# A change to a kernel

A Trainium2 kernel in raw Bass. Each change is traced through the code before it is run; then its result is given, and at the end why.

## The inputs

From the reference program:

~~~python
kernel_name = 'mk_vit_tower_cls_d1_tok_img256_84b0ac'
~~~

The reference program's inputs, by name, type and shape:

~~~text
x: float32 [16, 512, 512, 1]
cls_tok: float32 [1, 1, 256]
L0_tok_pos_emb: float32 [4096, 64]
L0_tok_dense_w: float32 [256, 256]
L0_tok_dense_b: float32 [256]
L0_attn_W_Q: float32 [256, 256]
L0_attn_W_K: float32 [256, 256]
L0_attn_W_V: float32 [256, 256]
L0_ffn_router_w: float32 [8, 256]
L0_ffn_w1: float32 [8, 256, 256]
L0_ffn_b1: float32 [8, 256]
L0_ffn_w2: float32 [8, 256, 256]
L0_ffn_b2: float32 [8, 256]
~~~

## The kernel

This version passes the check below. Parts that the changes do not touch are left out, as marked.

~~~python
from contextlib import ExitStack
import numpy as np
import concourse.bass as bass
from concourse import mybir
F32 = mybir.dt.float32
F32R = mybir.dt.float32r
U32 = mybir.dt.uint32
I32 = mybir.dt.int32
BF16 = mybir.dt.bfloat16
ALU = mybir.AluOpType
ACT = mybir.ActivationFunctionType
AX = mybir.AxisListType
P = 128
IMG, PATCH = 512, 16
B = 16
D = 256
KC = D // P
S = (IMG // PATCH) ** 2
TILES = 4
W = TILES * P
NJ = S // W
NB = B * NJ
E = 8
GAMMA = 0.96875
DECAY = GAMMA ** P
EPS = 1e-5
TOKENS = B * (S + 1)
REC = D + 16
AT_SHARE, AT_ROW = D, D + E
REGION = TOKENS + W
DUMMY = E
NX = (2 * TOKENS + E * (W - 1)) // W
STEPS = 4
NX = -(-NX // STEPS) * STEPS
# ... lines 35 to 43 stand in the diff
    with top:
        def sem(name):
            return top.enter_context(nc.semaphore(name))
        def wait(eng, s, value):
            if not isinstance(value, int) or value > 0:
                eng.wait_ge(s, value)
        def sb(name, shape, dt=F32):
            return top.enter_context(nc.sbuf_tensor(name, shape, dt))
        pair = [top.enter_context(nc.psum_tensor(f"pair{n}", [P, 2, 512], F32)) for n in range(4)]
# ... lines 53 to 58 stand in the diff
        cls_scattered, pads_stored = sem("cls_scattered"), sem("pads_stored")
        arrivals = [(s, SCATTERS * B) for s in scattered] + [(cls_scattered, 32), (pads_stored, PADS)]
# ... lines 61 to 72 stand in the diff
            return ctx.enter_context(nc.sbuf_tensor(name, shape, dt))
        mask_sb = sb("mask_sb", [P, P])
        iota_sb = sb("iota_sb", [P, E])
        before_sb = sb("before_sb", [P, 2, P])
        before_bf = sb("before_bf", [P, 2, P], BF16)
        rows_sb = sb("rows_sb", [P, NJ, TILES])
# ... lines 79 to 81 left out
        numbers_sb = sb("numbers_sb", [P, NX])
# ... lines 83 to 141 left out
        fuller = sb("fuller", [P, E, MOST])
        blocks_of = sb("blocks_of", [P, E])
        blocks_to = sb("blocks_to", [P, E])
        ones = sb("ones", [P, E])
        past, past_blocks = (buf[:, 0, :, :].rearrange("p a n -> p (a n)")[:, 0:NX * E]
                             .rearrange("p (x e) -> p x e", e=E) for buf in (by_cos, by_sin))
# ... lines 148 to 153 stand in the diff
        s0 = sb("s0", [P, 1])
        loaded = sem("loaded")
        x_loaded, x_hi_done, x_lo_done = sem("x_loaded"), sem("pixels_hi_done"), sem("pixels_lo_done")
        dense_split = sem("dense_split")
        half_set = sem("half_set")
        qkv_split = sem("qkv_split")
# ... lines 160 to 181 left out
        place_steps = sem("place_steps")
        row_done, begun, pad_done = sem("row_done"), sem("begun"), sem("pad_done")
        table = sem("table")
        raw_loaded = sem("raw_loaded")
        cls_mm, cls_qkv, cls_state = sem("cls_mm"), sem("cls_qkv"), sem("cls_state")
        cls_score, split_hi = sem("cls_score"), sem("split_hi")
# ... lines 188 to 194 stand in the diff
            return (j + d) % NJ
        def image(i, j, d):
            return i + (j + d) // NJ
        def lives(i, j, d):
            return not isinstance(i, int) or 0 <= NJ * i + j + d < NB
        def own(i, j, d=0):
            return NJ * i + j + d + 1
# ... lines 202 to 223 left out
        def _(sp):
            for dst, src in ((ident_sb[:, :], ident), (mask_sb[:, :], mask), (iota_sb[:, :], iota),
                             (h0[:, 0, 0, :], cls_rows), (router_sb[:, :, :], router_fm),
                             (dense_sb[:, :, :], dense_w.rearrange("(k p) n -> p k n", p=P)),
                             (bias_sb[:, :], dense_b), (pos_sb[:, :, :], pos_fm),
                             (qkv_sb[:, 0, :, :], wq.rearrange("(k p) n -> p k n", p=P)),
                             (qkv_sb[:, 1, :, :], wk.rearrange("(k p) n -> p k n", p=P)),
# ... lines 231 to 237 stand in the diff
                wait(sp, x_hi_done, own(i, j, -1))
                wait(sp, x_lo_done, own(i, j, -1))
                sp.dma_start(x_sb[:, :, :], x_fm[bass.ds(NJ * i + j, 1)].rearrange("a p k t -> (a p) k t"))\
                    .then_inc(x_loaded, 16)
            def store_r(i, j):
                sp.wait_ge(r_done, both(i, j))
                sp.dma_start(out[bass.ds(i * (S + 1) + 1 + j * W, W)].rearrange("(c p) n -> p c n", p=P),
# ... lines 245 to 251 left out
            for b in range(NX - MIN_X):
                sp.dma_start(records[E * REGION + b * W:E * REGION + (b + 1) * W].rearrange("(p c) n -> p c n", p=P),
                             pad[:, :, :]).then_inc(pads_stored, 16)
            sp.dma_start(out[TOKENS:TOKENS + W].rearrange("(p c) n -> p c n", p=P), pad[:, :, 0:D]).then_inc(pads_stored, 16)
            for e in range(E):
                for m, w in enumerate((w1, w2)):
                    sp.dma_start(raw[:, e, m, :, :], w[e].rearrange("(k p) n -> p k n", p=P)).then_inc(raw_loaded, 16)
# ... lines 259 to 265 left out
            for e in range(E):
                end = nc.values_load(end_of[0:1, e:e + 1], engines=[sp.engine], min_val=e * REGION,
                                     max_val=e * REGION + TOKENS)
                sp.dma_start(records[bass.ds(end, W)].rearrange("(p c) n -> p c n", p=P), pad[:, :, :])\
# ... lines 270 to 275 left out
        def _(pe):
            def split_product(dst, x, w, x_stationary):
                passes = [(k, a, b) for k in range(KC) for a, b in ((0, 1), (1, 0), (0, 0))]
                for n, (k, a, b) in enumerate(passes):
                    lhs, rhs = (x[a](k), w[b](k)) if x_stationary else (w[b](k), x[a](k))
                    mm = pe.matmul(dst, lhs, rhs, start=(n == 0), stop=(n == len(passes) - 1))
                return mm
            def half_bank(buf, c, width=D):
                return buf[:, c // 2, (c % 2) * D:(c % 2) * D + width]
            def transpose_tiles(src, dst, ready, base, tiles, done):
                for k in range(KC):
                    for c in range(tiles):
                        if k == 0:
                            pe.wait_ge(ready, base + c + 1)
                        mm = pe.transpose(dst[:, k, c * P:(c + 1) * P], src[:, c, k * P:(k + 1) * P], ident_sb[:, :])
                    mm.then_inc(done, 1)
            def project(i, j):
# ... lines 293 to 295 left out
                for c in range(TILES):
                    x = [lambda k, half=half: half[:, k, c * P:(c + 1) * P] for half in (x_hi, x_lo)]
                    w = [lambda k, half=half: half[:, k, :] for half in (dense_hi, dense_lo)]
                    mm = split_product(half_bank(pair[0], c), x, w, True)
                    if c % 2:
                        mm.then_inc(h0_mm, 1)
# ... lines 302 to 304 left out
            def qkv(i, j):
# ... lines 306 to 308 left out
                for m, dst, done in ((1, pair[1], k_mm), (0, pair[0], q_mm)):
# ... lines 310 to 314 left out
                    for f in range(KC):
                        w = [lambda k, half=half: half[:, m, k, f * P:(f + 1) * P] for half in (qkv_hi, qkv_lo)]
                        split_product(dst[:, f, :], x, w, False).then_inc(done, 1)
                wait(pe, z_done, states_through(i, j, -1))
                for c in range(TILES):
                    x = [lambda k, half=half: half[:, k, c * P:(c + 1) * P] for half in (a_hi, a_lo)]
                    w = [lambda k, half=half: half[:, 2, k, :] for half in (qkv_hi, qkv_lo)]
                    mm = split_product(half_bank(pair[2], c), x, w, True)
                    if c % 2:
                        mm.then_inc(v_mm, 1)
            def scores(i, j):
                pe.wait_ge(rope_done, 2 * own(i, j))
                for c in range(TILES):
                    for k in range(KC):
                        mm = pe.matmul(pair[1][:, 0, c * P:(c + 1) * P], k_sb[:, k, c * P:(c + 1) * P],
                                       q_sb[:, j, k, c * P:(c + 1) * P], start=(k == 0), stop=(k == KC - 1))
                mm.then_inc(s_mm, 1)
                pe.wait_ge(v_done, 2 * own(i, j))
                for c in range(TILES):
                    for k in range(KC):
                        mm = pe.transpose(pair[2][:, c // 2, (c % 2) * D + k * P:(c % 2) * D + (k + 1) * P],
                                          k_sb[:, k, c * P:(c + 1) * P], ident_sb[:, :])
                    if c % 2:
                        mm.then_inc(kt_mm, 1)
            def state_steps(i, j):
                pe.wait_ge(p_done, own(i, j))
                pe.wait_ge(placed, both(i, j, -2))
                for c in state_tiles(j):
                    if c % 2 == 0:
                        pe.wait_ge(kt_done, 2 * own(i, j, -1) + 1 + c // 2)
                    for k in range(KC):
                        mm = pe.matmul(pair[1 + c // 2][:, c % 2, k * D:(k + 1) * D],
                                       kt_sb[:, c, k * P:(k + 1) * P], v_sb[:, j, c, :], start=True, stop=True)
                    mm.then_inc(dz_mm, 1)
            def retention(i, j):
                pe.wait_ge(p_done, own(i, j))
                for c in range(TILES):
# ... lines 352 to 356 left out
                    mm = pe.matmul(half_bank(pair[3], c), p_sb[:, c, :], v_sb[:, j, c, :], start=False, stop=True)
                    if c % 2:
                        mm.then_inc(o_mm, 1)
# ... lines 360 to 366 left out
            def logits(src, tiles):
                for c in range(tiles):
                    for k in range(KC):
                        mm = pe.matmul(pair[0][:, 0, c * E:(c + 1) * E], src[:, k, c * P:(c + 1) * P],
                                       router_sb[:, k, :], start=(k == 0), stop=(k == KC - 1))
                mm.then_inc(lg_mm, 1)
            def ranks(parts):
                dst = pair[1][:, 1, 0:(TILES + 1) * E]
                pe.matmul(dst[:, 0:TILES * E], before_bf[0:parts, 0, :],
                          taken[0:parts, :, :].rearrange("p c e -> p (c e)"), start=True, stop=False)
                for c in range(TILES - 1):
                    later = TILES - 1 - c
                    pe.matmul(dst[:, (c + 1) * E:TILES * E].rearrange("p (c e) -> p c e", e=E),
                              before_bf[0:parts, 1, :], taken[0:parts, c:c + 1, :].to_broadcast([parts, later, E]),
                              start=False, stop=(c == TILES - 2))
                for c in range(TILES):
                    mm = pe.matmul(dst[:, TILES * E:], before_bf[0:parts, 1, :], taken[0:parts, c, :],
                                   start=(c == 0), stop=(c == TILES - 1))
                mm.then_inc(rank_mm, 1)
            pe.wait_ge(loaded, LOADS)
            for c in range(S // P):
                for k in range(KC):
                    mm = pe.matmul(half_bank(pair[c // TILES], c % TILES), pos_sb[:, k, c * P:(c + 1) * P],
                                   dense_sb[:, k, :], start=(k == 0), stop=(k == KC - 1))
            mm.then_inc(posw_mm, 1)
# ... lines 392 to 395 left out
            for m in range(3):
                x = [lambda k, half=half: half[:, k, 0:P] for half in (a_hi, a_lo)]
                w = [lambda k, half=half: half[:, m, k, :] for half in (qkv_hi, qkv_lo)]
                mm = split_product(half_bank(pair[2], m), x, w, True)
            mm.then_inc(cls_mm, 1)
            pe.wait_ge(cls_qkv, 3)
            for k in range(KC):
                mm = pe.matmul(pair[3][:, 0, k * D:(k + 1) * D], k0[0:1, k * P:(k + 1) * P], v0[0:1, :],
                               start=True, stop=True)
            mm.then_inc(cls_mm, 1)
# ... lines 406 to 444 left out
        def _(act):
            def copy_banks(dst, src, need, count, done):
                for m in range(2):
                    act.wait_ge(need, count + m + 1)
                    act.activation(dst(m), src[:, m, :], ACT.Copy).then_inc(done, 1)
            def high_x(i, j):
# ... lines 451 to 453 left out
                act.activation(x_hi[:, :, :], x_sb[:, :, :], ACT.Copy).then_inc(x_hi_done, 1)
# ... lines 455 to 472 left out
            act.wait_ge(loaded, LOADS)
            act.activation(dense_hi[:, :, :], dense_sb, ACT.Copy).then_inc(dense_split, 1)
            for m in range(2):
                act.wait_ge(at_mm, m + 1)
                act.activation(a_hi[:, m, 0:P], pair[3][:, m, 0:P], ACT.Copy).then_inc(a_hi_done, 1)
            act.wait_ge(cls_mm, 1)
            act.activation(q0, pair[2][:, 0, 0:D], ACT.Copy).then_inc(cls_qkv, 1)
            act.activation(k0, pair[2][:, 0, D:2 * D], ACT.Copy).then_inc(cls_qkv, 1)
            act.activation(v0, pair[2][:, 1, 0:D], ACT.Copy).then_inc(cls_qkv, 1)
            act.wait_ge(cls_mm, 2)
            act.activation(z_sb[:, 0, :, :].rearrange("p k n -> p (k n)"), pair[3][:, 0, :], ACT.Copy)\
                .then_inc(cls_state, 1)
            for m in range(2):
                act.wait_ge(nt_mm, m + 1)
                act.activation(nt_sb[:, 1, m, 0:P], pair[0][:, m, 0:P], ACT.Copy).then_inc(nt_done, 1)
# ... lines 488 to 505 left out
        def _(dve):
            def take_moments(which, src, tiles, turn_no):
                for c in range(tiles):
                    ins = dve.bn_stats(stats[which][:, c, :], src[:, c, :])
                ins.then_inc(stats_done[which], 1)
                wait_apart(dve, stats_done[which], turn_no + 1)
                for c in range(tiles):
                    ins = dve.bn_aggr(moments[which][:, c, :], stats[which][:, c, :])
                ins.then_inc(moments_done[which], 1)
            def norm(which, src, dst, tiles, turn_no, free):
# ... lines 516 to 518 left out
                for c in range(tiles):
                    dve.tensor_scalar(dst[:, c, :], src[:, c, :], moments[which][:, c, 0:1], rstd[which][:, c:c + 1],
                                      ALU.subtract, ALU.mult).then_inc(normed[which], 1)
            def two_tiles(buf, m):
                return buf[:, 2 * m:2 * m + 2, :].rearrange("p c n -> p (c n)")
            def add_position(i, j):
                wait(dve, h1_done, 2 * both(i, j, -2))
                for m in range(2):
                    dve.wait_ge(h0_mm, 2 * own(i, j, -1) + m + 1)
                    dve.tensor_tensor(two_tiles(h0[:, j, :, :], m), pair[0][:, m, :],
                                      two_tiles(posw, 2 * j + m), ALU.add).then_inc(h0_done, 1)
# ... lines 530 to 534 left out
            def low_a(i, j):
                wait(dve, v_mm, 2 * own(i, j, -1))
                for m in range(2):
                    dve.wait_ge(a_hi_done, 2 * both(i, j, -1) + m + 1)
                    dve.tensor_tensor(a_lo[:, m, :], pair[3][:, m, :], a_hi[:, m, :].bitcast(F32), ALU.subtract)\
                        .then_inc(a_lo_done, 1)
            def rotate(i, j, m):
                src, mm, tables = ((pair[1], k_mm, 2), (pair[0], q_mm, 0))[m]
                wait(dve, rope_done, 2 * own(i, j, -1) - 1 + m)
                dve.wait_ge(mm, 2 * own(i, j))
                for dst, table in ((by_cos, tables), (by_sin, tables + 1)):
                    ins = dve.tensor_tensor(dst[:, m, :, :], src[:, :, :],
                                            rope_sb[:, table, j:j + 1, :].to_broadcast([P, 2, W]), ALU.mult)
                ins.then_inc(rope_mult, 1)
            def masked(i, j):
                dve.wait_ge(s_mm, own(i, j))
                wait(dve, o_mm, 2 * own(i, j, -1))
                dve.tensor_tensor(p_sb[:, :, :], pair[1][:, 0, :].rearrange("p (c n) -> p c n", c=TILES),
                                  mask_sb[:, :].unsqueeze(1).to_broadcast([P, TILES, P]), ALU.mult)\
                    .then_inc(p_done, 1)
            def states(i, j, tiles):
                for c in tiles:
# ... lines 557 to 560 left out
                    dve.scalar_tensor_tensor(z_sb[:, n + 1, :, :].rearrange("p k n -> p (k n)"),
                                             z_sb[:, n, :, :].rearrange("p k n -> p (k n)"), DECAY,
                                             pair[1 + c // 2][:, c % 2, :], ALU.mult, ALU.add).then_inc(z_done, 1)
            def after_retention(i, j):
                dve.wait_ge(r_done, both(i, j, -1))
                for m in range(2):
                    dve.wait_ge(o_mm, 2 * own(i, j, -1) + m + 1)
                    dve.tensor_tensor(two_tiles(h1, m), pair[3][:, m, :], two_tiles(h0[:, j, :, :], m), ALU.add)\
# ... lines 569 to 582 left out
            def router(tiles, turn_no, j):
# ... lines 584 to 586 left out
                def step(ins):
                    ins.then_inc(route, 1)
                    landed[0] = landed[0] + 1
                def steps_landed():
                    dve.wait_ge(route, landed[0])
                wait_apart(dve, lg_done, turn_no + 1)
                for c in range(tiles):
                    ins = dve.max(top8[:, c, :], lg[:, c, :])
                ins.then_inc(top_done, 1)
                dve.wait_ge(top_done, turn_no + 1)
                dve.tensor_tensor(below[:, T, :], lg[:, T, :], top8[:, T, 0:1].to_broadcast(shape), ALU.subtract)\
                    .then_inc(below_done, 1)
                for c in range(tiles):
                    ins = dve.max_index(idx8[:, c, :], top8[:, c, :], lg[:, c, :])
                ins.then_inc(idx_done, 1)
                dve.wait_ge(idx_done, turn_no + 1)
                step(dve.tensor_copy(idxf[:, T, :], idx8[:, T, 0:2]))
                steps_landed()
                experts = iota_sb[:, :].unsqueeze(1).to_broadcast(shape)
                step(dve.tensor_tensor(hit0[:, T, :], experts, idxf[:, T, 0:1].to_broadcast(shape), ALU.is_equal))
                step(dve.tensor_tensor(hit1[:, T, :], experts, idxf[:, T, 1:2].to_broadcast(shape), ALU.is_equal))
                dve.wait_ge(expo_done, turn_no + 1)
                step(dve.tensor_reduce(zsum[:, T], expo[:, T, :], AX.X, ALU.add))
                steps_landed()
                step(dve.reciprocal(zrec[:, T], zsum[:, T]))
                step(dve.tensor_tensor(hits[:, T, :], hit0[:, T, :], hit1[:, T, :], ALU.add))
                steps_landed()
                wait(dve, rank_mm, turn_no)
                step(dve.tensor_copy(taken[:, T, :], hits[:, T, :]))
                step(dve.tensor_tensor(prob[:, T, :], expo[:, T, :], zrec[:, T].unsqueeze(2).to_broadcast(shape),
                                       ALU.mult))
                steps_landed()
                step(dve.tensor_tensor(picked[:, T, :], prob[:, T, :], hits[:, T, :], ALU.mult))
                steps_landed()
                step(dve.tensor_reduce(psum2[:, T], picked[:, T, :], AX.X, ALU.add))
                steps_landed()
                step(dve.tensor_scalar(psum2[:, T], psum2[:, T], 1e-12, None, ALU.max))
                steps_landed()
                step(dve.reciprocal(prec2[:, T], psum2[:, T]))
                steps_landed()
                step(dve.tensor_tensor(rec[:, j, T, AT_SHARE:AT_SHARE + E], picked[:, T, :],
                                       prec2[:, T].unsqueeze(2).to_broadcast(shape), ALU.mult))
            def places(turn_no, j, buffer_free):
# ... lines 630 to 632 left out
                dve.tensor_tensor(place[:, :, :], ranked[:, 0:TILES, :],
                                  free[:, :].unsqueeze(1).to_broadcast([P, TILES, E]), ALU.add)\
                    .then_inc(place_steps, 1)
                dve.wait_ge(place_steps, base + 1)
                dve.tensor_tensor(free[:, :], ranked[:, TILES, :], free[:, :], ALU.add).then_inc(placed, 1)
                for n, hit in enumerate((hit0, hit1)):
                    dve.tensor_tensor(mine[:, n, :, :], place[:, :, :], hit[:, :, :], ALU.mult)\
                        .then_inc(place_steps, 1)
                dve.wait_ge(place_steps, base + 3)
                dve.tensor_reduce(minef[:, :, :], mine[:, :, :, :], AX.X, ALU.add).then_inc(place_steps, 1)
# ... lines 643 to 645 left out
            def output_rows(i, j):
                dve.wait_ge(place_steps, PLACE * both(i, j, -1))
                dve.tensor_copy(rec[:, j, :, AT_ROW:AT_ROW + 1].bitcast(U32), rows_sb[:, j, :].unsqueeze(2))\
                    .then_inc(row_done, 1)
                dve.wait_ge(row_done, 2 * own(i, j, -1) + 1)
                dve.tensor_scalar(rows_sb[:, j, :], rows_sb[:, j, :], float(S + 1), None, ALU.add).then_inc(row_done, 1)
            dve.memset(half[:, :], -0.5).then_inc(half_set, 1)
            dve.wait_ge(loaded, LOADS)
# ... lines 654 to 656 left out
            dve.tensor_tensor(dense_lo[:, :, :], dense_sb, dense_hi[:, :, :].bitcast(F32), ALU.subtract)\
# ... lines 658 to 667 left out
            dve.tensor_copy(pad[:, :, AT_ROW:AT_ROW + 1].bitcast(U32),
                            pad_row_sb[:, :].unsqueeze(2)).then_inc(pad_done, 1)
# ... lines 670 to 672 left out
            for c in range(S // P):
                ins = dve.tensor_tensor(posw[:, c, :], pair[c // 4][:, (c // 2) % 2, (c % 2) * D:(c % 2) * D + D],
                                        bias_sb[:, :], ALU.add)
            ins.then_inc(posw_done, 1)
            for m in range(2):
                dve.wait_ge(a_hi_done, m + 1)
                dve.tensor_tensor(a_lo[:, m, 0:P], pair[3][:, m, 0:P], a_hi[:, m, 0:P].bitcast(F32), ALU.subtract)\
                    .then_inc(a_lo_done, 1)
            dve.wait_ge(cls_qkv, 3)
            dve.tensor_tensor(qk0, q0, k0, ALU.mult).then_inc(cls_score, 1)
            dve.wait_ge(cls_score, 1)
            dve.tensor_reduce(s0[:, :], qk0, AX.X, ALU.add).then_inc(cls_score, 1)
            dve.wait_ge(cls_score, 2)
            dve.scalar_tensor_tensor(h1[:, 0, :], v0, s0[:, 0:1], h0[:, 0, 0, :], ALU.mult, ALU.add)\
# ... lines 687 to 731 left out
            def step(ins):
                ins.then_inc(table, 1)
                made[0] += 1
            def steps_landed():
                dve.wait_ge(table, made[0])
            def by_expert(buf, n):
                return buf[:, :].unsqueeze(1).to_broadcast([P, n, E])
            dve.wait_ge(placed, NB + 1)
            dve.wait_ge(rope_done, 2 * NB)
            step(dve.tensor_tensor(count[:, :], free[:, :], starts_sb[:, :], ALU.subtract))
            step(dve.tensor_copy(end_of[:, :], free[:, :]))
            steps_landed()
            step(dve.tensor_tensor(fuller[:, :, :], count[:, :].unsqueeze(2).to_broadcast([P, E, MOST]),
                                   steps_sb[:, :].unsqueeze(1).to_broadcast([P, E, MOST]), ALU.is_gt))
            steps_landed()
            step(dve.tensor_reduce(blocks_of[:, :], fuller[:, :, :], AX.X, ALU.add))
            steps_landed()
            step(dve.tensor_tensor_scan(blocks_to[:, :], ones[:, :], blocks_of[:, :], 0.0, ALU.mult, ALU.add))
            steps_landed()
            step(dve.tensor_tensor(past[:, :, :], numbers_sb[:, :].unsqueeze(2).to_broadcast([P, NX, E]),
                                   by_expert(blocks_to, NX), ALU.is_ge))
            steps_landed()
            step(dve.tensor_reduce(expert_f[:, :], past[:, :, :], AX.X, ALU.add))
            step(dve.tensor_tensor(past_blocks[:, :, :], past[:, :, :], by_expert(blocks_of, NX), ALU.mult))
            steps_landed()
            step(dve.tensor_reduce(skipped[:, :], past_blocks[:, :, :], AX.X, ALU.add))
            steps_landed()
            step(dve.tensor_tensor(skipped[:, :], numbers_sb[:, :], skipped[:, :], ALU.subtract))
            steps_landed()
            step(dve.tensor_scalar(skipped[:, :], skipped[:, :], float(W), None, ALU.mult))
            steps_landed()
# ... lines 763 to 769 stand in the diff
        @block.gpsimd
        def _(pool):
            def inverse_deviation(which, tiles, turn_no):
                wait_apart(pool, moments_done[which], turn_no + 1)
                pool.tensor_scalar(var_eps[which][:, 0:tiles], moments[which][:, 0:tiles, 1], EPS, None, ALU.add)\
# ... lines 775 to 778 left out
            def low_x(i, j):
                pool.wait_ge(x_hi_done, own(i, j))
                wait(pool, h0_mm, 2 * own(i, j, -1))
                pool.tensor_tensor(x_lo[:, :, :], x_sb[:, :, :], x_hi[:, :, :].bitcast(F32), ALU.subtract)\
                    .then_inc(x_lo_done, 1)
            def rotate(i, j, m):
                if m == 1:
                    wait(pool, o_mm, 2 * own(i, j, -2))
                    dst = q_sb[:, j, :, :]
                else:
                    wait(pool, kt_mm, 2 * own(i, j, -1))
                    dst = k_sb[:, :, :]
                pool.wait_ge(rope_mult, 2 * own(i, j, -1) + m + 1)
                pool.tensor_tensor(dst[:, 0, :], by_cos[:, m, 0, :], by_sin[:, m, 1, :], ALU.subtract)
                pool.tensor_tensor(dst[:, 1, :], by_cos[:, m, 1, :], by_sin[:, m, 0, :], ALU.add)\
                    .then_inc(rope_done, 1)
            def residual(i, j):
# ... lines 796 to 799 left out
                pool.tensor_tensor(r_sb[:, j, :, :], h1[:, :, :], rec[:, j, :, 0:D], ALU.add).then_inc(r_done, 1)
            def scatter(i, j, tiles):
                wait_apart(pool, row_done, 2 * own(i, j, -1) + 1)
                for c in tiles:
                    for n in range(2):
                        pool.indirect_dma_start(records, bass.IndirectOffsetOnAxis(ap=place_of[:, j, n, c:c + 1], axis=0),
# ... lines 806 to 809 left out
            pool.wait_ge(loaded, LOADS)
            whole = "p m k n -> p (m k n)"
            pool.tensor_scalar(qkv_hi[:, :, :, :].rearrange(whole), qkv_sb[:, :, :, :].rearrange(whole), 1.0, 0.0,
                               ALU.mult, ALU.add).then_inc(split_hi, 1)
            pool.wait_ge(split_hi, 1)
            pool.tensor_tensor(qkv_lo[:, :, :, :].rearrange(whole), qkv_sb[:, :, :, :].rearrange(whole),
                               qkv_hi[:, :, :, :].rearrange(whole).bitcast(F32), ALU.subtract).then_inc(qkv_split, 1)
            inverse_deviation(1, 1, 0)
            pool.wait_ge(normed[1], 1)
            pool.tensor_tensor(r_sb[:, 1, 0, :], h1[:, 0, :], rec[:, 1, 0, 0:D], ALU.add).then_inc(r_done, 1)
            pool.wait_ge(place_steps, PLACE)
            for n in range(2):
                pool.indirect_dma_start(records, bass.IndirectOffsetOnAxis(ap=place_of[0:B, 1, n, 0:1], axis=0),
# ... lines 823 to 825 left out
            def turn(i, j):
# ... lines 827 to 835 left out
                if lives(i, j, -1):
                    residual(image(i, j, -1), parity(j, -1))
                if lives(i, j, -2):
                    scatter(image(i, j, -2), j, range(TILES // 2))
                if lives(i, j, 2):
# ... lines 841 to 847 stand in the diff
            return ctx.enter_context(nc.sbuf_tensor(name, shape, dt))
# ... lines 849 to 882 stand in the diff
            half = m * SIDE + KC * D
            eng.wait_ge(w_hi_done, n + 1)
            return eng.tensor_tensor(every[:, e, half:half + KC * D], raw[:, e, m, :, :].rearrange("p k n -> p (k n)"),
                                     every[:, e, m * SIDE:half].bitcast(F32), ALU.subtract)
        def own(i, j, d=0):
            return STEPS * i + j + d + 1
        def lives(i, j, d):
            return not isinstance(i, int) or 0 <= STEPS * i + j + d < NX
        def at(i, j, d):
            return i + (j + d) // STEPS, (j + d) % STEPS
        def schedule(eng, turn):
            for j in range(STEPS):
                turn(0, j)
            with eng.Fori(1, NX // STEPS - 1) as i:
                for j in range(STEPS):
                    turn(i, j)
            for j in range(STEPS):
                turn(NX // STEPS - 1, j)
        block = ctx.enter_context(nc.Block())
        @block.sync
        def _(sp):
            def load(i, j):
                wait(sp, t_mm, 2 * own(i, j, -STEPS))
                wait(sp, share_here, own(i, j, -STEPS))
                first = nc.values_load(record_of[0:1, bass.ds(STEPS * i + j, 1)], engines=[sp.engine], min_val=0,
# ... lines 908 to 915 stand in the diff
            for j in range(STEPS):
                load(0, j)
            def turn(i, j):
                if lives(i, j, STEPS):
                    load(*at(i, j, STEPS))
            schedule(sp, turn)
            for j in range(STEPS):
                sp.wait_ge(added[j], ADDS * (NX // STEPS))
        @block.tensor
        def _(pe):
            def transposes(i, j):
# ... lines 927 to 929 left out
                for k in range(KC):
                    for c in range(TILES):
                        mm = pe.transpose(pair[0][:, k, c * P:(c + 1) * P], x_in[:, j, c, k * P:(k + 1) * P],
                                          ident_sb[:, :])
                    mm.then_inc(t_mm, 1)
            def first(i, j):
# ... lines 936 to 941 left out
                for f in range(KC):
                    n = 0
                    for k in range(KC):
                        for h, x in ((1, x_hi), (0, x_lo), (0, x_hi)):
                            mm = pe.matmul(pair[1 + 2 * o][:, f, :], w[:, h, k, f * P:(f + 1) * P], x[:, k, :],
                                           start=(n == 0), stop=(n == 3 * KC - 1))
                            n += 1
                    mm.then_inc(h_mm, 1)
            def second(i, j):
                o = j % 2
# ... lines 952 to 968 stand in the diff
            pe.wait_ge(w_lo_done, 2 * E - POOLS)
# ... lines 970 to 977 stand in the diff
                if lives(i, j, 2):
                    transposes(*at(i, j, 2))
                second(i, j)
            schedule(pe, turn)
        @block.scalar
        def _(act):
            def high_x(i, j):
                for k in range(KC):
                    wait(act, h_mm, 2 * own(i, j, -1))
                    act.wait_ge(t_mm, 2 * own(i, j, -1) + k + 1)
                    act.activation(x_hi[:, k, :], pair[0][:, k, :], ACT.Copy).then_inc(x_hi_done, 1)
# ... lines 989 to 993 left out
                    act.wait_ge(h_mm, 2 * own(i, j, -1) + f + 1)
                    act.activation(g[:, o, f, :], pair[1 + 2 * o][:, f, :], ACT.Gelu, bias=bias[:, o, f:f + 1])\
                        .then_inc(gelu_done, 1)
            def high_g(i, j):
                o = j % 2
# ... lines 999 to 1010 stand in the diff
            high_g(0, 0)
            def turn(i, j):
                if lives(i, j, 1):
# ... lines 1014 to 1022 stand in the diff
                return nc.values_load(expert_of[0:1, bass.ds(STEPS * i + j, 1)], engines=[dve.engine], min_val=0,
                                      max_val=E - 1)
            def low_x(i, j):
                for k in range(KC):
                    dve.wait_ge(x_hi_done, 2 * own(i, j, -1) + k + 1)
                    dve.tensor_tensor(x_lo[:, k, :], pair[0][:, k, :], x_hi[:, k, :].bitcast(F32), ALU.subtract)\
                        .then_inc(x_lo_done, 1)
            def take_w1(i, j):
                e = expert(i, j)
                wait(dve, gelu_done, 2 * own(i, j, -2))
                dve.sem_inc(apart, 1)
                dve.tensor_copy(w1_sb[:, j % 2, :], every[:, bass.ds(e, 1), 0:SIDE].rearrange("p a n -> p (a n)"))
                dve.tensor_copy(bias[:, j % 2, :], b1_sb[:, bass.ds(e, 1), :].rearrange("p a n -> p (a n)"))\
# ... lines 1036 to 1044 stand in the diff
                o = j % 2
# ... lines 1046 to 1093 stand in the diff
                        out, bass.IndirectOffsetOnAxis(ap=row_of[:, j, c:c + 1], axis=0),
                        y_sb[:, j % 2, c, :], None, compute_op=ALU.add).then_inc(added[j], 16)
# ... lines 1096 to 1102 stand in the diff
def _tables():
    inv_freq = (np.float32(1.0) / np.float32(10000.0) ** (np.arange(0, D, 2, dtype=np.float32) / np.float32(D)))
    angle = (inv_freq[:, None] * np.arange(1, S + 1, dtype=np.float32)[None, :]).astype(np.float64)
    at = np.arange(S) % P
    grow, fall = GAMMA ** (at + 1.0), GAMMA ** (P - 1.0 - at)
    rope = np.stack([np.cos(angle) * grow, np.sin(angle) * grow, np.cos(angle) * fall, np.sin(angle) * fall], axis=1)
    j, i = np.arange(P)[:, None], np.arange(P)[None, :]
    mask = np.where(j <= i, GAMMA ** -float(P), 0.0)
    t = np.arange(P)
    f32 = np.float32
    return {
        "rope": rope.reshape(P, 4, NJ, W).astype(np.float32),
        "mask": mask.astype(np.float32),
        "ident": np.eye(P, dtype=np.float32),
        "iota": np.broadcast_to(np.arange(E, dtype=np.float32), (P, E)),
        "before": np.stack([t[:, None] < t[None, :], np.ones((P, P))], axis=1).astype(f32),
        "rows": (1 + np.arange(NJ)[:, None] * W + np.arange(TILES)[None, :] * P + t[:, None, None]).astype(f32),
        "cls_row": ((t % B) * (S + 1)).astype(f32)[:, None],
        "pad_row": (TOKENS + np.arange(W).reshape(P, TILES)).astype(f32),
# ... lines 1122 to 1128 stand in the diff
    import concourse.bacc as _bacc
    from concourse import mybir as _mybir
    from concourse.bass_utils import run_bass_kernel_spmd as _run
    a = {k: _np.asarray(v) for k, v in inputs.items()}
    halves = _np.concatenate([_np.arange(0, D, 2), _np.arange(1, D, 2)])
    x = _patches(a["x"].reshape(B, IMG, IMG)).reshape(B, KC, P, NJ, W).transpose(0, 3, 2, 1, 4).reshape(NB, P, KC, W)
    g = IMG // 8
    pos = a["L0_tok_pos_emb"].reshape(g, g, 8, 8).transpose(0, 2, 1, 3).reshape(1, IMG, IMG)
    given = {
# ... lines 1138 to 1140 left out
        "dense_b": _np.broadcast_to(a["L0_tok_dense_b"], (P, D)),
        "cls_rows": _np.broadcast_to(a["cls_tok"].reshape(1, D), (P, D)),
        "wq": a["L0_attn_W_Q"][:, halves],
        "wk": a["L0_attn_W_K"][:, halves],
        "wv": a["L0_attn_W_V"],
        "router_fm": a["L0_ffn_router_w"].T.reshape(KC, P, E).transpose(1, 0, 2),
# ... lines 1147 to 1153 stand in the diff
    arrays, args = {}, {}
    for name in _INS:
        v = _np.ascontiguousarray(given[name])
        arrays[name] = v
        args[name] = nc.dram_tensor(name, v.shape, _mybir.dt.from_np(v.dtype), kind="ExternalInput").ap()
    out = nc.dram_tensor("out", (TOKENS + W, D), _mybir.dt.float32, kind="ExternalOutput").ap()
# ... lines 1160 to 1162 left out
~~~

## The check

Each version is built for the chip and then run in the instruction-level simulator with its race detector on. The run must end, and the outputs must be finite and agree with the reference within bounds. A version can fail by a data race, a semaphore race, a deadlock, NaN or inf, wrong values, a read of memory that it has not written, or a refusal by the build. The simulator fills memory that was never written with NaN and refuses most reads of bytes that still belong to an earlier tile.

## Change 1, to the kernel above

~~~diff
--- before.py
+++ after.py
@@ -35,9 +35,10 @@
 MIN_X = -(-2 * TOKENS // W)
 MOST = -(-TOKENS // W)
 SCATTERS = 16 * 2 * TILES
+ADDS = 16 * TILES
 PADS = 16 * (NX - MIN_X + 1 + E)
 def vit_kernel(nc, x_fm, pos_fm, dense_w, dense_b, cls_rows, wq, wk, wv, router_fm, w1, b1_fm, w2, b2,
-               rope, mask, ident, iota, before, rows, cls_row, pad_row, starts, steps, numbers, hi_lo, out):
+               rope, mask, ident, iota, before, rows, cls_row, pad_row, starts, steps, numbers, adds_before, out):
     assert NX - MOST > 0
     records = nc.dram_tensor("records", [E * REGION + NX * W, REC], F32, kind="Internal").ap()
     top = ExitStack()
@@ -53,6 +54,7 @@
         raw = sb("raw", [P, E, 2, KC, D])
         expert_of = sb("expert_of", [P, NX], I32)
         record_of = sb("record_of", [P, NX], I32)
+        adds_due = sb("adds_due", [P, NX], I32)
         pad = sb("pad", [P, TILES, REC])
         ident_sb = sb("ident_sb", [P, P])
         scattered = [sem(f"scattered{j}") for j in range(NJ)]
@@ -61,12 +63,12 @@
         phase1(nc, sem, wait, pair, raw, expert_of, record_of, pad, ident_sb, scattered, cls_scattered, pads_stored,
                records, x_fm, pos_fm, dense_w, dense_b, cls_rows,
                wq, wk, wv, router_fm, w1, w2, rope, mask, ident, iota, before, rows, cls_row, pad_row, starts, steps,
-               numbers, out)
-        phase2(nc, sem, wait, pair, raw, expert_of, record_of, ident_sb, arrivals, records, b1_fm, b2, hi_lo, out)
+               numbers, adds_before, adds_due, out)
+        phase2(nc, sem, wait, pair, raw, expert_of, record_of, adds_due, ident_sb, arrivals, records, b1_fm, b2, out)
 def phase1(nc, sem, wait, pair, raw, expert_of, record_of, pad, ident_sb, scattered, cls_scattered, pads_stored,
            records, x_fm, pos_fm, dense_w, dense_b, cls_rows,
            wq, wk, wv, router_fm, w1, w2, rope, mask, ident, iota, before, rows, cls_row, pad_row, starts, steps,
-           numbers, out):
+           numbers, adds_before, adds_due, out):
     ctx = ExitStack()
     with ctx:
         def sb(name, shape, dt=F32):
@@ -148,6 +150,9 @@
         expert_f = sb("expert_f", [P, NX])
         skipped = sb("skipped", [P, NX])
         real_expert = sb("real_expert", [P, NX])
+        stays = sb("stays", [P, NX])
+        added_less = sb("added_less", [P, NX])
+        adds_before_sb = sb("adds_before_sb", [P, NX])
         record_f = sb("record_f", [P, NX])
         end_of = sb("end_of", [P, E], I32)
         q0, k0, v0, qk0 = (by_sin[:, 0, n // 2, n % 2 * D:(n % 2 + 1) * D] for n in range(4))
@@ -188,7 +193,7 @@
         r_stored = [sem(f"r_stored{j}") for j in range(NJ)]
         cls_stored = sem("cls_stored")
         apart = sem("apart")
-        LOADS = 20 * 16
+        LOADS = 21 * 16
         ROUTE = 13
         PLACE = 5
         def parity(j, d):
@@ -231,7 +236,7 @@
                              (qkv_sb[:, 2, :, :], wv.rearrange("(k p) n -> p k n", p=P)),
                              (before_sb[:, :, :], before), (rows_sb[:, :, :], rows), (cls_row_sb[:, :], cls_row),
                              (pad_row_sb[:, :], pad_row), (steps_sb[:, :], steps), (numbers_sb[:, :], numbers),
-                             (starts_sb[:, :], starts),
+                             (starts_sb[:, :], starts), (adds_before_sb[:, :], adds_before),
                              (rope_sb[:, 0:2, :, :], rope[:, 0:2]), (rope_sb[:, 2:4, :, :], rope[:, 2:4])):
                 sp.dma_start(dst, src).then_inc(loaded, 16)
             def load_x(i, j):
@@ -763,7 +768,17 @@
             step(dve.scalar_tensor_tensor(record_f[:, :], expert_f[:, :], float(REGION), skipped[:, :], ALU.mult,
                                           ALU.add))
             step(dve.tensor_scalar(real_expert[:, :], expert_f[:, :], float(E - 1), None, ALU.min))
-            steps_landed()
+            step(dve.tensor_tensor(stays[:, 1:], expert_f[:, 1:], expert_f[:, :NX - 1], ALU.is_equal))
+            step(dve.tensor_scalar(added_less[:, :], adds_before_sb[:, :], 1.0, None, ALU.subtract))
+            steps_landed()
+            step(dve.tensor_tensor(past[:, :, 0], real_expert[:, :], expert_f[:, :], ALU.is_equal))
+            step(dve.tensor_tensor(stays[:, 1:], stays[:, 1:], added_less[:, 1:], ALU.mult))
+            steps_landed()
+            step(dve.tensor_tensor(stays[:, 1:], stays[:, 1:], past[:, 1:, 0], ALU.mult))
+            steps_landed()
+            step(dve.tensor_tensor(stays[:, 1:], adds_before_sb[:, 1:], stays[:, 1:], ALU.subtract))
+            steps_landed()
+            step(dve.tensor_copy(adds_due[:, 1:], stays[:, 1:]))
             step(dve.tensor_copy(record_of[:, :], record_f[:, :]))
             step(dve.tensor_copy(expert_of[:, :], real_expert[:, :]))
             steps_landed()
@@ -841,7 +856,8 @@
                     low_x(image(i, j, 2), j)
             schedule(pool, turn)
             scatter(B - 1, NJ - 1, range(TILES // 2, TILES))
-def phase2(nc, sem, wait, pair, raw, expert_of, record_of, ident_sb, arrivals, records, b1_fm, b2, hi_lo, out):
+def phase2(nc, sem, wait, pair, raw, expert_of, record_of, adds_due, ident_sb, arrivals, records, b1_fm,
+           b2, out):
     ctx = ExitStack()
     with ctx:
         def sb(name, shape, dt=F32):
@@ -849,34 +865,29 @@
         SIDE = 2 * KC * D
         every = sb("every", [P, E, 2 * SIDE], F32R)
         b1_sb = sb("b1_sb", [P, E, KC])
-        b2_sb = sb("b2_sb", [2, E, D])
-        b2_hi = sb("b2_hi", [2, E, D], F32R)
-        b2_part = sb("b2_part", [2, E, D])
-        b2_rows = sb("b2_rows", [2, E, D], F32R)
-        hi_lo_sb = sb("hi_lo_sb", [2, 2])
-        ones_row = sb("ones_row", [2, P], F32R)
+        b2_sb = sb("b2_sb", [P, E, D])
         w1_sb = sb("w1_sb", [P, 2, SIDE], F32R)
         bias = sb("bias", [P, 2, KC])
-        share = sb("share", [P, 2, TILES])
+        out_bias = sb("out_bias", [P, STEPS, D])
+        share = sb("share", [P, STEPS, TILES])
         row_of = sb("row_of", [P, STEPS, TILES], U32)
         x_in = sb("x_in", [P, STEPS, TILES, REC])
         x_hi = sb("x_hi", [P, KC, W], F32R)
         x_lo = sb("x_lo", [P, KC, W], F32R)
         g = raw[:, 0:2, :, :, :].rearrange("p o k a n -> p o k (a n)")
         y_sb = raw[:, 2:4, :, :, :].rearrange("p o m k n -> p o (m k) n")
+        y_full = sb("y_full", [P, TILES, D])
         g_hi = sb("g_hi", [P, 2, KC, W], F32R)
         g_lo = sb("g_lo", [P, 2, KC, W], F32R)
         apart = sem("apart_p2")
-        small_in, w_hi_done, b2_steps = sem("small_in"), sem("w_hi_done"), sem("b2_steps")
+        small_in, w_hi_done = sem("small_in"), sem("w_hi_done")
         w_lo_done, w_lo_pool = sem("w_lo_done"), sem("w_lo_pool")
-        ones_set = sem("ones_set")
         x_loaded = [sem(f"records_in{n}") for n in range(STEPS)]
         t_mm, x_hi_done, x_lo_done = sem("t_mm"), sem("x_hi_done"), sem("x_lo_done")
         w1_here, share_here = sem("w1_here"), sem("share_here")
         h_mm, gelu_done, g_hi_done, g_lo_done = sem("h_mm"), sem("gelu_done"), sem("g_hi_done"), sem("g_lo_done")
-        y_mm, y_done = sem("y_mm"), sem("y_done")
+        y_mm, y_full_done, y_done = sem("y_mm"), sem("y_full_done"), sem("y_done")
         added = [sem(f"added{n}") for n in range(STEPS)]
-        ADDS = 16 * TILES
         POOLS = 5
         def w_lo(eng, n):
             e, m = n // 2, n % 2
@@ -908,8 +919,7 @@
                                        max_val=E * REGION + (NX - 1) * W)
                 sp.dma_start(x_in[:, j, :, :], records[bass.ds(first, W)].rearrange("(p c) n -> p c n", p=P))\
                     .then_inc(x_loaded[j], 16)
-            for dst, src in ((b2_sb[0:1, :, :], b2.unsqueeze(0)), (b2_sb[1:2, :, :], b2.unsqueeze(0)),
-                             (hi_lo_sb[:, :], hi_lo), (b1_sb[:, :, :], b1_fm)):
+            for dst, src in ((b2_sb[:, :, :], b2), (b1_sb[:, :, :], b1_fm)):
                 sp.dma_start(dst, src).then_inc(small_in, 16)
             for s, count in arrivals:
                 sp.wait_ge(s, count)
@@ -952,17 +962,15 @@
                 e = nc.values_load(expert_of[0:1, bass.ds(STEPS * i + j, 1)], engines=[pe.engine], min_val=0,
                                    max_val=E - 1)
                 pe.wait_ge(g_lo_done, own(i, j))
-                wait(pe, y_done, own(i, j, -1))
+                wait(pe, y_full_done, own(i, j, -1))
                 for c in range(TILES):
                     dst = pair[2][:, c // 2, (c % 2) * D:(c % 2) * D + D]
-                    pe.matmul(dst, ones_row[:, :], b2_rows[:, bass.ds(e, 1), :].rearrange("p a n -> p (a n)"),
-                              start=True, stop=False)
                     n = 0
                     for k in range(KC):
                         for x, h in ((g_hi, 1), (g_lo, 0), (g_hi, 0)):
                             part = SIDE + (h * KC + k) * D
                             w = every[:, bass.ds(e, 1), part:part + D].rearrange("p a n -> p (a n)")
-                            mm = pe.matmul(dst, x[:, o, k, c * P:(c + 1) * P], w, start=False, stop=(n == 3 * KC - 1))
+                            mm = pe.matmul(dst, x[:, o, k, c * P:(c + 1) * P], w, start=(n == 0), stop=(n == 3 * KC - 1))
                             n += 1
                 mm.then_inc(y_mm, 1)
             transposes(0, 0)
@@ -970,8 +978,6 @@
             pe.wait_ge(w_lo_pool, POOLS)
             first(0, 0)
             transposes(0, 1)
-            pe.wait_ge(b2_steps, 3)
-            pe.wait_ge(ones_set, 1)
             def turn(i, j):
                 if lives(i, j, 1):
                     first(*at(i, j, 1))
@@ -999,12 +1005,18 @@
                 wait(act, y_mm, own(i, j, -2))
                 act.wait_ge(gelu_done, 2 * own(i, j))
                 act.activation(g_hi[:, o, :, :], g[:, o, :, :], ACT.Copy).then_inc(g_hi_done, 1)
+            def weigh(i, j):
+                act.wait_ge(share_here, own(i, j))
+                act.wait_ge(y_full_done, own(i, j))
+                ii, jj = at(i, j, -2)
+                wait(act, added[jj], ADDS * (ii + 1))
+                for c in range(TILES):
+                    ins = act.activation(y_sb[:, j % 2, c, :], y_full[:, c, :], ACT.Copy, scale=share[:, j, c:c + 1])
+                ins.then_inc(y_done, 1)
             for e in range(E):
                 for m in range(2):
                     act.activation(every[:, e, m * SIDE:m * SIDE + KC * D],
                                    raw[:, e, m, :, :].rearrange("p k n -> p (k n)"), ACT.Copy).then_inc(w_hi_done, 1)
-            act.wait_ge(small_in, 16 * 4)
-            act.activation(b2_hi[:, :, :], b2_sb[:, :, :], ACT.Copy).then_inc(b2_steps, 1)
             high_x(0, 0)
             gelu(0, 0)
             high_x(0, 1)
@@ -1014,9 +1026,12 @@
                     gelu(*at(i, j, 1))
                 if lives(i, j, 2):
                     high_x(*at(i, j, 2))
+                if lives(i, j, -1):
+                    weigh(*at(i, j, -1))
                 if lives(i, j, 1):
                     high_g(*at(i, j, 1))
             schedule(act, turn)
+            weigh(NX // STEPS - 1, STEPS - 1)
         @block.vector
         def _(dve):
             def expert(i, j):
@@ -1036,9 +1051,11 @@
                     .then_inc(w1_here, 1)
             def take_share(i, j):
                 e = expert(i, j)
-                wait(dve, y_done, own(i, j, -2))
+                wait(dve, y_done, own(i, j, -STEPS))
+                wait(dve, added[j], ADDS * i)
                 dve.sem_inc(apart, 1)
-                dve.tensor_copy(share[:, j % 2, :].unsqueeze(2), x_in[:, j, :, bass.ds(AT_SHARE + e, 1)])
+                dve.tensor_copy(out_bias[:, j, :], b2_sb[:, bass.ds(e, 1), :].rearrange("p a n -> p (a n)"))
+                dve.tensor_copy(share[:, j, :].unsqueeze(2), x_in[:, j, :, bass.ds(AT_SHARE + e, 1)])
                 dve.tensor_copy(row_of[:, j, :].unsqueeze(2), x_in[:, j, :, AT_ROW:AT_ROW + 1].bitcast(U32))\
                     .then_inc(share_here, 1)
             def low_g(i, j):
@@ -1046,48 +1063,44 @@
                 dve.wait_ge(g_hi_done, own(i, j))
                 dve.tensor_tensor(g_lo[:, o, :, :], g[:, o, :, :], g_hi[:, o, :, :].bitcast(F32), ALU.subtract)\
                     .then_inc(g_lo_done, 1)
-            def weigh(i, j):
+            def add_b2(i, j):
                 dve.wait_ge(share_here, own(i, j))
                 dve.wait_ge(y_mm, own(i, j))
-                ii, jj = at(i, j, -2)
-                wait(dve, added[jj], ADDS * (ii + 1))
-                for c in range(TILES):
-                    ins = dve.tensor_scalar(y_sb[:, j % 2, c, :], pair[2][:, c // 2, (c % 2) * D:(c % 2) * D + D],
-                                            share[:, j % 2, c:c + 1], None, ALU.mult)
-                ins.then_inc(y_done, 1)
-            dve.memset(ones_row[:, :].bitcast(F32), 1.0).then_inc(ones_set, 1)
+                wait(dve, y_done, own(i, j, -1))
+                dve.tensor_tensor(y_full[:, :, :], pair[2][:, :, :].rearrange("p b (c n) -> p (b c) n", n=D),
+                                  out_bias[:, j:j + 1, :].to_broadcast([P, TILES, D]), ALU.add)\
+                    .then_inc(y_full_done, 1)
             for n in range(POOLS, 2 * E):
                 w_lo(dve, n).then_inc(w_lo_done, 1)
             low_x(0, 0)
-            dve.wait_ge(small_in, 16 * 4)
+            dve.wait_ge(small_in, 16 * 2)
             dve.wait_ge(w_lo_done, 2 * E - POOLS)
             dve.wait_ge(w_lo_pool, POOLS)
             take_w1(0, 0)
             take_share(0, 0)
-            dve.tensor_scalar(b2_part[:, :, :], b2_sb[:, :, :], hi_lo_sb[:, 0:1], None, ALU.mult).then_inc(b2_steps, 1)
-            dve.wait_ge(b2_steps, 2)
-            dve.scalar_tensor_tensor(b2_rows[:, :, :], b2_hi[:, :, :].bitcast(F32), hi_lo_sb[:, 1:2], b2_part[:, :, :],
-                                     ALU.mult, ALU.add).then_inc(b2_steps, 1)
             take_w1(0, 1)
             low_x(0, 1)
-            low_g(0, 0)
             def turn(i, j):
+                if lives(i, j, -1):
+                    add_b2(*at(i, j, -1))
+                low_g(i, j)
                 if lives(i, j, 2):
                     take_w1(*at(i, j, 2))
                     low_x(*at(i, j, 2))
                 if lives(i, j, 1):
                     take_share(*at(i, j, 1))
-                    low_g(*at(i, j, 1))
-                weigh(i, j)
             schedule(dve, turn)
+            add_b2(NX // STEPS - 1, STEPS - 1)
         @block.gpsimd
         def _(pool):
             for n in range(POOLS):
                 w_lo(pool, n).then_inc(w_lo_pool, 1)
             def turn(i, j):
                 pool.wait_ge(y_done, own(i, j))
-                ii, jj = at(i, j, -1)
-                wait(pool, added[jj], ADDS * (ii + 1))
+                if lives(i, j, -1):
+                    due = nc.values_load(adds_due[0:1, bass.ds(STEPS * i + j, 1)], engines=[pool.engine], min_val=1,
+                                         max_val=ADDS * (NX // STEPS))
+                    pool.wait_ge(added[(j - 1) % STEPS], due)
                 pool.sem_inc(apart, 1)
                 for c in range(TILES):
                     pool.indirect_dma_start(
@@ -1096,7 +1109,7 @@
             schedule(pool, turn)
 _INS = ("x_fm", "pos_fm", "dense_w", "dense_b", "cls_rows", "wq", "wk", "wv", "router_fm", "w1", "b1_fm", "w2",
         "b2", "rope", "mask", "ident", "iota", "before", "rows", "cls_row", "pad_row", "starts", "steps", "numbers",
-        "hi_lo")
+        "adds_before")
 def _patches(img):
     n, g = img.shape[0], IMG // PATCH
     return img.reshape(n, g, PATCH, g, PATCH).transpose(0, 2, 4, 1, 3).reshape(n, D, S)
@@ -1122,7 +1135,7 @@
         "starts": np.broadcast_to(np.arange(E, dtype=f32) * REGION, (P, E)),
         "steps": np.broadcast_to(np.arange(MOST, dtype=f32) * W, (P, MOST)),
         "numbers": np.broadcast_to(np.arange(NX, dtype=f32), (P, NX)),
-        "hi_lo": np.array([[0, 1], [1, -1]], f32),
+        "adds_before": np.broadcast_to(((np.arange(NX) - 1) // STEPS + 1).astype(f32) * ADDS, (P, NX)),
     }
 def kernel(**inputs):
     import numpy as _np
@@ -1147,7 +1160,7 @@
         "w1": a["L0_ffn_w1"],
         "b1_fm": a["L0_ffn_b1"].reshape(E, KC, P).transpose(2, 0, 1),
         "w2": a["L0_ffn_w2"],
-        "b2": a["L0_ffn_b2"],
+        "b2": _np.broadcast_to(a["L0_ffn_b2"], (P, E, D)),
         **_tables(),
     }
     nc = _bacc.Bacc("TRN2", target_bir_lowering=False, num_devices=1)
~~~

### Trace

1. The hunks, in order.
   - Constants: `ADDS = 16 * TILES` = 64 becomes global. `adds_before` replaces `hi_lo`.
   - Top scope: `adds_due` [P, NX] I32.
   - Phase 1: `stays`, `added_less`, `adds_before_sb`; LOADS 20 to 21; a DVE chain that fills `adds_due[:, 1:]`.
   - Phase 2 buffers: `b2_sb` [P, E, D]; `out_bias` and `share` with four slots; `y_full`. The b2 split and `ones_row` go.
   - SP: two small loads.
   - PE: the bias matmul goes, and `start=(n == 0)`.
   - ACT: new `weigh`, y_full to y_sb. DVE: `add_b2`, with new order and waits.
   - Pool: waits `added[(j - 1) % STEPS]` for a loaded count.
   - Host: `adds_before` table, b2 broadcast.

2. Loads. One tuple joins the list, so 21 DMAs of 16 match `LOADS = 21 * 16`. In phase 2 two DMAs give 32, and DVE waits `16 * 2` before the first `take_share`. Both counts close.

3. Counts. TOKENS = 16*1025 = 16400. The first NX is (32800 + 4088)//512 = 72, already a multiple of 4. `adds_before[n]` = ((n-1)//4+1)*64: n=1 gives 64, n=4 gives 64, n=5 gives 128, n=71 gives 1152. Block n-1 is in slot (n-1)%4 of round (n-1)//4, so these are full counts. The `values_load` range is 1 to 64*18 = 1152. Column 0 of `adds_due` is never written; Pool skips it through `lives(0, 0, -1)`.

4. Does the chain read before its inputs land? `real_expert`, the first `stays` and `added_less` precede one `steps_landed()`. Then `past[:, :, 0]` and the product are written, then waited; each later product and subtraction is also waited. The last three copies precede the existing final wait. `past` was last read by the `past_blocks` step, which landed long before. For an equal real expert, due = 64-(64-1)*1*1 = 1; otherwise it is `adds_before`. Dummy blocks have expert_f = 8 and real_expert = 7, so they take the full count.

5. Could unequal experts overlap in `out`? Take blocks 0, 1, 2 of expert 0 and block 3 of expert 1. Block 3 waits added[2] for block 2. Block 1 seems loose, but ACT `weigh(3)` waits `added[1]` through `at(i, j, -2)`, and Pool waits `y_done` 4. Block 0 is covered by weigh(2), earlier on ACT. So block n always follows n-2 and older; only n-1 needs the loaded count.

6. Could n-1 and n of one expert share a row? A token holds a given expert once, and only an expert's final block has pad rows. Its successor has another expert_f, including expert 7 followed by dummy 8, and waits fully. The rows are disjoint. The Trainium skill's page "DMA: Bandwidth & Descriptors" warns that accumulating DMAs lose additions on the same bytes; none are shared here. The four DMAs inside a block were already unordered over disjoint rows.

7. Can different increments meet `pool.wait_ge(added[0], 1)` at block 1? Four DMAs of block 0, all from Pool, each add 16, so a count of 1 is reached early. The same DMA page says an intermediate value does not show which bytes landed. No access relies on this wait, however: block 1 reads y_sb slot 1 and row_of slot 1, ordered by y_done. At n >= 5 the slot already stands at 64 or more from a completed round. A detector that treats the four increments as rivals could still object; the printed lines do not settle that. This stays the main risk.

8. y_full and PSUM. `add_b2(n)` waits y_mm n+1 and y_done n, so ACT finished reading y_full of n-1. PE `second(n)` waits y_full_done n before pair[2] is overwritten. The view [P,2,512] becomes [P,4,256], with one PSUM input beside SBUF `out_bias`. With `start=(n == 0)`, column halves of one bank form sequential groups; c=1's start clears bits over the bank, but c=0's group is already complete and its data stays.

9. Slots. `take_share(n)` writes out_bias, share and row_of slot j. It waits y_done n-3, covering block n-4's `weigh` and, before it, `add_b2`. It waits `added[j] >= ADDS * i`, covering all DMAs of earlier rounds that read row_of. For round 1, slot 0 this is 64: exactly block 0. ACT `weigh` waits share_here. DVE `add_b2` waits share_here too, so out_bias has landed behind the last copy in issue order. y_sb reuse waits added of n-2; for n=0 and 1 the count is 0 and is skipped.

10. y_sb aliases raw experts 2 and 3. ACT writes it only after y_full_done, and DVE reached that only after w_lo_done 11 and w_lo_pool 5. The raw readers are finished.

11. Deadlock. In turn n, DVE's `add_b2(n-1)` needs PE's second(n-1), whose g_lo came in DVE turn n-1. ACT's weigh(n-1) needs that add_b2 and added(n-3), issued by Pool. `low_g(n)` needs g_hi(n) from the end of ACT turn n-1. high_x(n+2), placed before weigh, needs PE transposes after first(n+1), whose x_lo and w1 came in DVE turn n-1. take_share(n+1) needs y_done for n-3. No cycle appears. The tail calls add_b2(71) and weigh(71), which feed Pool turn 71.

12. Removed waits. `b2_steps` and `ones_set` guarded only the removed matmul and the removed b2 split. The ACT Copy takes a [P,1] scale, a form the Trainium skill's page "ScalarE: Activation LUTs" allows as a per-partition operand.

13. Weighing. The riskiest access is the unordered accumulate of two neighbouring same-expert blocks; token uniqueness closes its rows, and the n-2 wait plus the full count at each expert change and at each dummy block closes the others. The count-1 wait is a possible semaphore complaint, not a data fault. The forecast is a pass.

Verdict before the run: it passes the check (chance of passing: 69 in 100).

### Result

The version failed with a semaphore race.

~~~text
SemaphoreRace: Pool (I-6640) waits for semaphore $190 added0 >= 1, which can be met by Pool (I-6618) (incremented it to 16) and also by Pool (I-6627) (incremented it to 64): on hardware the wait may pass after either.
~~~

## Trying a fix

Step 7 found it: semaphore $190 is `added[0]`, I-6618 and I-6627 are block 0's first and fourth adds, and I-6640 is block 1's wait. `added_less` turns 64 into 1. A repair can make `due` a whole-round boundary; changing `added_less` supplies it for every slot.

~~~diff
--- before.py
+++ after.py
@@ -770,5 +770,6 @@
             step(dve.tensor_scalar(real_expert[:, :], expert_f[:, :], float(E - 1), None, ALU.min))
             step(dve.tensor_tensor(stays[:, 1:], expert_f[:, 1:], expert_f[:, :NX - 1], ALU.is_equal))
-            step(dve.tensor_scalar(added_less[:, :], adds_before_sb[:, :], 1.0, None, ALU.subtract))
+            step(dve.tensor_scalar(added_less[:, :], adds_before_sb[:, :], float(ADDS), float(ADDS), ALU.subtract,
+                                   ALU.min))
             steps_landed()
             step(dve.tensor_tensor(past[:, :, 0], real_expert[:, :], expert_f[:, :], ALU.is_equal))
@@ -1099,5 +1100,5 @@
                 pool.wait_ge(y_done, own(i, j))
                 if lives(i, j, -1):
-                    due = nc.values_load(adds_due[0:1, bass.ds(STEPS * i + j, 1)], engines=[pool.engine], min_val=1,
+                    due = nc.values_load(adds_due[0:1, bass.ds(STEPS * i + j, 1)], engines=[pool.engine], min_val=ADDS,
                                          max_val=ADDS * (NX // STEPS))
                     pool.wait_ge(added[(j - 1) % STEPS], due)
~~~

Blocks 1 to 4 now wait for 64, the full round. From block 5, a same-expert block waits for the previous round's total. The increments of block n-1 beyond it are ordered after that total through `take_share`, `share_here`, `weigh` and `y_done`, so they are safe. Overlap survives from block 5 on, and no wait for zero arises. The remaining risk is that the detector objects to the unordered accumulates of neighbouring blocks, which the first error may have hidden. Chance of passing: 85 in 100.

The patched version passed the check.

The run confirms that the patched version passes the check; it was not run on a chip. The patch cures the fault: every target is now a completed round's total. It gives up the overlap of blocks 1 to 4 with a same-expert predecessor and keeps it from block 5 on. The new `min_val=ADDS` only states the new lower bound; no run tested it alone. The printed code shows no other place to mend.

## Why change 1 failed

The rule that decides the case is that, on a semaphore that only DMAs raise, as here, an increment which a wait does not count must be ordered after the wait or after the increments that it counts. The message shows it broken: a count of 1 is met by the first add alone, and the other three adds of block 0 are ordered after neither that add nor the wait.

Before the change, Pool waited `added[jj]` for `ADDS * (ii + 1)`, a full round of the preceding block's slot, so all four adds were counted.

By the code only the checker objects: same-expert rows are disjoint and `weigh` covers n-2, so nothing relies on that early wait.

The trace in hindsight. Step 7 went wrong. It computed the decisive fact, that "a count of 1 is reached early" with four increments of 16 possible, then set it aside because "No access relies on this wait", and called the detector's view unsettled.

That assumed a semaphore race needs a data access behind it. The check lists semaphore races separately from data races, and the message names no data access.

The printed code showed it: `min_val=1`, `ADDS` = 64 from four DMAs of 16, and no wait on `added[0]` ordered before block 1's. ACT's first real one is in `weigh(2)`, and `take_share(0, 0)` skips its own at count 0. Step 13 then ranked this as a possible complaint, though the race is there whenever blocks 0 and 1 share an expert.

Step 7's remark that from n = 5 the slot already stands at 64 or more is sound, and the patched version builds on it by waiting there for the previous round's total. It does not help n = 1 to 4. Steps 3 and 4 recount correctly. Steps 5 and 6 hold and are why the early pass does no harm.

To carry over. When a change turns a DMA wait's target into a computed value, list the values it can take and check that each is a complete total of increments already forced or counted in full by that wait, and that every increment beyond it is ordered after the wait or after the counted ones. A target inside a group of unordered increments is a semaphore race here even if no data depends on it.
